# A change to a kernel

A Trainium2 kernel in raw Bass. Each change is traced through the code before it is run; then its result is given, and at the end why.

## The inputs

From the reference program:

~~~python
kernel_name = 'mk_conv_seq_d2_conv_nchw512_d00502'
_drawn_inputs = setup_inputs
def setup_inputs(seed: int = 0):
    np.random.seed(seed)
    _w = jnp.asarray
    def _rec_inputs():
        import jax
        import jax.numpy as jnp
        _gk = jax.random.key(seed)
        x = -9.26e-05 + 0.9999 * jax.random.normal(jax.random.fold_in(_gk, 1), (8, 512, 96, 96), jnp.float32)
        return x
    x = _rec_inputs()
    def _L0_conv_setup():
        import jax, jax.numpy as jnp
        import numpy as np
        N, C, H, W = (8, 512, 96, 96)
        CQK = C // 8
        NEG = -1e+30
        key = jax.random.key(seed)
        ks = jax.random.split(key, 8)
        s = 0.02
        return {'x': jax.random.normal(ks[0], (N, C, H, W), dtype=jnp.float32), 'wq': jax.random.normal(ks[1], (CQK, C), dtype=jnp.float32) * s, 'bq': jax.random.normal(ks[2], (CQK,), dtype=jnp.float32) * s, 'wk': jax.random.normal(ks[3], (CQK, C), dtype=jnp.float32) * s, 'bk': jax.random.normal(ks[4], (CQK,), dtype=jnp.float32) * s, 'wv': jax.random.normal(ks[5], (C, C), dtype=jnp.float32) * s, 'bv': jax.random.normal(ks[6], (C,), dtype=jnp.float32) * s, 'gamma': jnp.float32(0.5)}
    _L0_conv_all = _L0_conv_setup()
    _L0_conv_in = {k: v for k, v in _L0_conv_all.items() if k in ('wq', 'bq', 'wk', 'bk', 'wv', 'bv', 'gamma', )}
    del _L0_conv_all
    def _L1_conv_setup():
        import jax, jax.numpy as jnp
        import numpy as np
        import jax.scipy.linalg as jsl
        EPS = 0.001
        GROUP_SIZE = 16
        key = jax.random.key(seed)
        x = jax.random.normal(key, (32, 512, 56, 56), dtype=jnp.float32)
        return {'x': x}
    _L1_conv_all = _L1_conv_setup()
    _L1_conv_in = {k: v for k, v in _L1_conv_all.items() if k in ()}
    del _L1_conv_all
    return {
        "x": x,
        "L0_conv_wq": _L0_conv_in["wq"],
        "L0_conv_bq": _L0_conv_in["bq"],
        "L0_conv_wk": _L0_conv_in["wk"],
        "L0_conv_bk": _L0_conv_in["bk"],
        "L0_conv_wv": _L0_conv_in["wv"],
        "L0_conv_bv": _L0_conv_in["bv"],
        "L0_conv_gamma": _L0_conv_in["gamma"],
    }
def setup_inputs(seed=0):
    import zlib
    import numpy as np
    out = dict(_drawn_inputs(seed))
    spreads = {}
    factors = {'L0_conv_bq': 8.0, 'L0_conv_bk': 8.0, 'L0_conv_bv': 8.0}
    for name, (base, spread) in spreads.items():
        noise = np.random.default_rng([zlib.crc32(name.encode()), seed]).standard_normal(out[name].shape)
        drawn = base * np.exp(spread * noise) if base else spread * noise
        out[name] = jnp.asarray(drawn.astype(out[name].dtype))
    for name, factor in factors.items():
        out[name] = (out[name] * factor).astype(out[name].dtype)
    return out
~~~

## The kernel

This version passes the check below. Parts that the changes do not touch are left out, as marked.

~~~python
from contextlib import ExitStack
import numpy as np
import concourse.bass as bass
from concourse import mybir
def criss_cross_whitening_kernel(nc, x, wq_t, bq, wk_t, bk, wv_t, bv, gamma, out):
    F32 = mybir.dt.float32
    F16 = mybir.dt.float16
    F32R = mybir.dt.float32r
    ALU = mybir.AluOpType
    ACT = mybir.ActivationFunctionType
    AX = mybir.AxisListType
    N, C, H, W = x.shape
    P = 128
    HW = H * W
    D = wq_t.shape[1]
    KC = C // P
    TP = 256
    NT = HW // TP
    SUB = TP // P
    TQ = 384
    NQ = HW // TQ
    QS = 6
    R = 8
    NG = H // R
    LS = 128
    RT = 4
    NTR = 2 * H // RT
    TB = 512
    NB = HW // TB
    SB = TB // P
    GS, EPS = 16, 0.001
    GROUPS = C // GS
    BPC = P // GS
    GC = 2 * P + 2
    HALF_TOP = 2.0 ** 15
    ATT_UP = 2.0 ** 14
    QP = 6
    PX = HW // QP
    assert NG % QP == 0 and NG // 4 == 3 and NG % 6 == 0 and NQ % QS == 0 and NB % 3 == 0 and NG % 3 == 0
    assert H == W and NT % 6 == 0 and NB % 2 == 0 and NG % 4 == 0 and H % R == 0 and KC % 2 == 0
    PAIR_A = NT
    PAIR_USES = PAIR_A + KC * 2 * NG
    PAIR_READY = KC * 2 * NG
    LINES = 2 * NG
    BANK_G = NTR
    BANK_USES = BANK_G + KC * NB
    UNITS = SUB * NT
    E_FIRST = 2
    C_SPLIT = E_FIRST + QP - 2
    C_FIRST = C_SPLIT + QP
    S_TILE = C_FIRST + QP + 2
    F_TILE = S_TILE + 2
    T_FIRST = F_TILE + 1
    TPT = 4
    X_AHEAD = 2
    R_LOAD = S_TILE
    R_BIAS = R_LOAD + 3
    Y_PIECE = 3 * TB
    YP = HW // Y_PIECE
    TURN_AT, GRAM_AT = 1, 4
    VS = 6
    RES = {cc * 2 * NG + 3 * p + TURN_AT + 3 + VS: (cc + 1, p) for cc in range(1, KC - 1) for p in range(YP)}
    assert GRAM_AT + NB <= 2 * NG and 2 * NG % VS == 0
    assert T_FIRST + NTR // TPT == NT - 1 and NTR % TPT == 0 and R_BIAS + 2 * YP < NT and NG // QP == SUB
    BIASED = KC * YP
    def first_group(t):
        if E_FIRST <= t < E_FIRST + QP:
            return (t - E_FIRST) * 2
        if C_FIRST <= t < C_FIRST + QP:
            return NG + (t - C_FIRST) * 2
        return None
    SMALL = 6
    CHAIN0 = 5
    BOUNDS = 14
    x_px = x.rearrange("n (k p) h w -> n p k (h w)", p=P)
    out_px = out.rearrange("n (k p) h w -> n k p (h w)", p=P)
    v_dram = nc.dram_tensor("v_dram", [N, KC, HW, 2, P], F16)
    y_dram = nc.dram_tensor("y_dram", [N, KC, P, HW], F32)
    v_rows = v_dram[:, :, :, :, :].rearrange("n k (y x) h c -> n k x y (h c)", x=W)
    v_cols = v_dram[:, :, :, :, :].rearrange("n k (y x) h c -> n k y x (h c)", x=W)
    v_tile = v_dram[:, :, :, :, :].rearrange("n k (q s) h c -> n q k (s h c)", s=SUB)
    gram_dram = nc.dram_tensor("gram_dram", [C, GC], F32)
    wmat_dram = nc.dram_tensor("wmat_dram", [GROUPS, GS, GS], F32)
    wbias_dram = nc.dram_tensor("wbias_dram", [GROUPS, GS], F32)
    ctx = ExitStack()
    with ctx:
        def sb(name, shape):
            return ctx.enter_context(nc.sbuf_tensor(name, shape, F32))
        def sem(name):
            return ctx.enter_context(nc.semaphore(name))
# ... lines 91 to 93 left out
        wv_hi = ctx.enter_context(nc.sbuf_tensor("wv_hi", [P, KC, C], F32R))
        wv_lo = ctx.enter_context(nc.sbuf_tensor("wv_lo", [P, KC, C], F32R))
        xt = sb("xt", [P, 2, KC, TP])
        xs = ctx.enter_context(nc.sbuf_tensor("xs", [P, 2, 2, KC, P], F32R))
        vbuf = ctx.enter_context(nc.sbuf_tensor("vbuf", [P, 2 * R * 2 * P], F16))
        ytr = ctx.enter_context(nc.sbuf_tensor("ytr", [P, 2, SB, GC], F16))
        pbuf = sb("pbuf", [P, 2 * RT * H])
        pstage = pbuf[0:H, :].rearrange("p (v r i) -> p v r i", v=2, r=RT)
        ytr_slots = [ytr[:, 0, :, :], ytr[:, 1, :, :],
                     pbuf[:, :].bitcast(F16)[:, 0:SB * GC].rearrange("p (s c) -> p s c", s=SB)]
# ... lines 104 to 114 left out
        vin = [place[:, u, :].rearrange("p (r c) -> p r c", r=R) for place in (xt_halves, xs_halves, vbuf_halves) for u in range(2)]
# ... lines 116 to 126 left out
        def row_piece(part, i):
            return part[:, i * PX:(i + 1) * PX]
        def col_piece(part, i):
            return part[:, i * R * H:(i + 1) * R * H].rearrange("p (l j) -> p l j", j=H)
        def qk_line(part, l):
            return part[0:D, l * H:(l + 1) * H]
        att_lines = att[0:H, :, :].rearrange("p o (l i) -> p (o l) i", i=H)
        att_parts = att[0:H, :, :].bitcast(F16).rearrange("p o (l h i) -> p (o l) h i", h=2, i=H)
        att4 = att[0:H, :, :].rearrange("p o (l i) -> p o l i", i=H)
        acc4 = qk[:, :, :].rearrange("p u (y x) -> p u y x", x=W)
# ... lines 137 to 142 left out
        v_up, v_down, y_up, y_down, y_down2, x_top, v_top, y_top, x_col = (cst[:, i:i + 1] for i in range(12, 21))
        qk_up, e_down, qk_top = (cst[:, i:i + 1] for i in range(21, 24))
        wqk_norm, bqk_sum = cst[:, 24:25], cst[:, 25:26]
        pair = ctx.enter_context(nc.psum_tensor("pair", [P, 2, 2, 512], F32))
        bank = ctx.enter_context(nc.psum_tensor("bank", [P, 2, 512], F32))
        misc = ctx.enter_context(nc.psum_tensor("misc", [P, 2, 512], F32))
        gram_ps, stat_ps = misc[:, 0, :], misc[:, 1, :]
        def as_lines(two_banks):
            return two_banks.rearrange("p b (r i) -> p (b r) i", i=LS)[:, :, 0:H]
        agg_lines = [as_lines(pair[:, v, :, :]) for v in range(2)]
        e_lines = [as_lines(bank[:, :, :]), as_lines(misc[:, :, :])]
        turn_ps = [bank[:, 0, :], bank[:, 1, :], stat_ps[:, :]]
        consts_loaded = sem("consts_loaded")
        consts_made = sem("consts_made")
        weights_scaled = sem("weights_scaled")
# ... lines 158 to 164 left out
        pair_ready = sem("pair_ready")
        pair_free = sem("pair_free")
# ... lines 167 to 175 left out
        bank_free = sem("bank_free")
# ... lines 177 to 183 left out
        biased = sem("biased")
        v_stored = [sem(f"v_stored{u}") for u in range(2)]
        v_loaded = [sem(f"v_loaded{u}") for u in range(VS)]
        group_max = sem("group_max")
        exp_done = sem("exp_done")
        masked = sem("masked")
        sums_done = sem("sums_done")
# ... lines 191 to 212 left out
        FT = 2304
        FN = HW // FT
        FB = 384
        HFB = FT // FB // 2
        TPN = KC * FN
        FS = 4
        KEPT = 2 * FN
        TILES = N * KC * FN
# ... lines 221 to 241 left out
        def place(i):
            if i < KEPT:
                return N - 1, KC - 2 + i // FN, i % FN
            return (i - KEPT) // TPN, (i - KEPT) % TPN // FN, i % FN
        block = ctx.enter_context(nc.Block())
        @block.sync
        def _(sp):
# ... lines 249 to 256 left out
            for n in range(0, N):
                def load_x(t):
                    sp.dma_start(xt[:, t % 2, :, :], x_px[n, :, :, t * TP:(t + 1) * TP]).then_inc(x_loaded[t % 2], 16)
                for u in range(QS):
                    sp.wait_ge(pair_free, n * PAIR_USES + 2)
                    sp.dma_start(xq[:, u, :, :], x_px[n, :, :, u * TQ:(u + 1) * TQ]).then_inc(xq_loaded[u], 16)
                for a, b in ((1, 2), (2, NQ // QS)):
# ... lines 264 to 268 left out
                    if a == 1:
                        for t in range(X_AHEAD):
                            load_x(t)
                def load_residual(cc, p):
                    if cc < 2:
                        sp.wait_ge(lines_ready, n * LINES + LINES)
                    else:
                        sp.wait_ge(bank_ready, n * BANK_USES + (BANK_G + (cc - 2) * NB + p * 3 + 5))
                        sp.wait_ge(y_stored[cc % 2][p], n * (KC // 2 * 16) + 32)
                    sp.dma_start(qk[:, cc % 2, p * Y_PIECE:(p + 1) * Y_PIECE],
                                 x_px[n, :, cc, p * Y_PIECE:(p + 1) * Y_PIECE]).then_inc(acc_loaded[cc % 2][p], 16)
                for t in range(X_AHEAD, NT):
                    sp.wait_ge(xs_lo, n * UNITS + (t - 1) * SUB)
                    load_x(t)
                    if 0 <= t - R_LOAD < 2 * YP:
                        load_residual(*divmod(t - R_LOAD, YP))
                def load_v(a):
                    cc, g = divmod(a, 2 * NG)
                    if a >= VS:
                        sp.wait_ge(pair_ready, n * PAIR_READY + (a - VS + 1))
                    elif a == 2:
                        sp.wait_ge(unit_read, n * UNITS + (UNITS + 4))
                    elif a == 4:
                        for u in range(2):
                            sp.wait_ge(v_stored[u], n * (8 * NT) + (8 * NT + 16))
                    lines = (v_rows, v_cols)[g // NG][n, cc, :, g % NG * R:(g % NG + 1) * R, :]
                    sp.dma_start(vin[a % VS][0:H, :, :], lines).then_inc(v_loaded[a % VS], 16)
                sp.wait_ge(xs_lo, n * UNITS + UNITS)
                for u in range(2):
                    sp.wait_ge(v_stored[u], n * (8 * NT) + (160 + 16))
                for a in range(KC * 2 * NG):
                    load_v(a)
                    if a in RES:
                        load_residual(*RES[a])
            def load_y(n, cc, f):
                sp.dma_start(fy[:, f, :], y_dram[n, cc, :, f * FT:(f + 1) * FT]).then_inc(fy_loaded[f], 16)
            sp.wait_ge(pair_free, N * PAIR_USES + 2)
            for u in range(2):
                for p in range(YP):
# ... lines 308 to 342 left out
        def _(pool):
            pool.memset(ident[:, :], 1.0).then_inc(consts_made, 1)
            pool.memset(gram_sb[:, :, :], 0.0).then_inc(consts_made, 1)
            pool.memset(ones_sq, 1.0).then_inc(consts_made, 1)
            pool.memset(ones_row[:, :], 1.0).then_inc(consts_made, 1)
            pool.memset(off_diag[:, :], 1.0).then_inc(consts_made, 1)
            pool.wait_ge(consts_made, 5)
            pool.affine_select(out=ident[:, :], in_=ident[:, :], compare_op=ALU.is_equal, fill=0.0, base=0,
                               pattern=[[-1, P]], channel_multiplier=1).then_inc(consts_made, 1)
            pool.affine_select(out=off_diag[:, :], in_=off_diag[:, :], compare_op=ALU.not_equal, fill=0.0, base=0,
                               pattern=[[-1, H]], channel_multiplier=1).then_inc(consts_made, 1)
            pool.wait_ge(consts_made, 7)
            for n in range(0, N):
                def low_part(t, q):
                    pool.wait_ge(xs_hi, n * UNITS + t * SUB + (q + 1))
                    pool.tensor_tensor(xs[:, q, 1, :, :], xt[:, t % 2, :, q::SUB], xs[:, q, 0, :, :].bitcast(F32),
                                       ALU.subtract).then_inc(xs_lo, 1)
                def mask(g):
                    pool.wait_ge(exp_done, n * LINES + (NG + g + 1))
                    cols = att4[:, 1, g * R:(g + 1) * R, :]
                    pool.tensor_tensor(cols, cols, off_diag[:, :].unsqueeze(1).broadcast_to([H, R, H]), ALU.mult).then_inc(masked, 1)
                def stage(i):
                    if i < 2:
                        pool.wait_ge(factors, n * 2 + 2)
                    else:
                        pool.wait_ge(bank_ready, n * BANK_USES + (i - 1 + 2))
                    l = i * RT
                    pool.tensor_tensor(pstage[:, i % 2, :, :], att_lines[:, l:l + RT, :],
                                       factor[:, l:l + RT].unsqueeze(2).broadcast_to([H, RT, H]),
                                       ALU.mult).then_inc(staged, 1)
                for q in range(SUB):
                    low_part(0, q)
                for t in range(NT):
                    e, late = first_group(t), first_group(t - 1)
                    i = (t - T_FIRST) * TPT
                    if late is not None and late >= NG:
                        mask(late + 1 - NG)
                    if t + 1 < NT:
                        low_part(t + 1, 0)
                    for v in (2, 3):
                        if 0 <= i and i + v < NTR:
                            stage(i + v)
                    if e is not None and e >= NG:
                        mask(e - NG)
                    if t + 1 < NT:
                        low_part(t + 1, 1)
                    if t == F_TILE:
                        stage(0)
                        stage(1)
                    for v in (4, 5):
                        if 0 <= i and i + v < NTR:
                            stage(i + v)
        @block.scalar
        def _(act):
# ... lines 397 to 409 left out
            for n in range(0, N):
                def high_part(t, q):
                    act.wait_ge(x_loaded[t % 2], n * (NT * 8) + (t // 2 + 1) * 16)
                    act.wait_ge(unit_read, n * UNITS + t * SUB + (q + 3))
                    nc.scalar.copy(xs[:, q, 0, :, :], xt[:, t % 2, :, q::SUB]).then_inc(xs_hi, 1)
                def values_high(t):
                    u = t % 2
                    act.wait_ge(unit_read, n * UNITS + t * SUB + (SUB + 4))
                    act.wait_ge(v_stored[u], n * (8 * NT) + t // 2 * 16 + 16)
                    nc.scalar.activation(vout[:, u, :, :, 0, :].rearrange("p k s c -> p s k c"),
                                         pair[:, u, :, :].rearrange("p s (k c) -> p s k c", c=P),
                                         ACT.Identity, scale=v_up).then_inc(v_high, 1)
                def store_v(t):
                    act.wait_ge(pair_free, n * PAIR_USES + (t + 3))
                    act.dma_start(v_tile[n, t * P:(t + 1) * P, :, :],
                                  vout[:, t % 2, :, :, :, :].rearrange("p k s h c -> p k (s h c)")).then_inc(v_stored[t % 2], 16)
                def exponentials(e):
                    act.wait_ge(line_free, n * LINES + (e + 3))
                    flat = att[0:H, :, :].rearrange("p o i -> p (o i)")[:, e * R * H:(e + 1) * R * H]
                    nc.scalar.activation(flat, flat, ACT.Exp, scale=e_down[0:H, :]).then_inc(exp_done, 1)
                def turned_high(i):
                    act.wait_ge(bank_ready, n * BANK_USES + (i + 3))
                    nc.scalar.activation(att_parts[:, i * RT:(i + 1) * RT, 0, :],
                                         bank[0:H, i % 2, 0:RT * H].rearrange("p (r i) -> p r i", i=H),
                                         ACT.Copy, scale=ATT_UP).then_inc(bank_high, 1)
                def add_bias(cc, p):
                    act.wait_ge(acc_loaded[cc % 2][p], n * (KC // 2 * 16) + (cc // 2 * 16 + 16))
                    piece = qk[:, cc % 2, p * Y_PIECE:(p + 1) * Y_PIECE]
                    nc.scalar.activation(piece, piece, ACT.Identity, bias=out_bias[:, cc:cc + 1]).then_inc(biased, 1)
# ... lines 439 to 448 left out
                def qk_part(i):
                    nc.scalar.activation(row_piece(qk_hi, i), row_piece(qk_raw, i), ACT.Identity, scale=qk_up).then_inc(qk_high, 1)
                def qk_col_part(g):
                    act.wait_ge(lines_ready, n * LINES + (g + 1))
                    nc.scalar.activation(col_piece(qk_hi, g), raw_cols[:, g * R:(g + 1) * R, :],
                                         ACT.Identity, scale=qk_up).then_inc(qk_high, 1)
                def move(i, part, moved):
                    act.dma_start(moved[0:D, i * PX:(i + 1) * PX], part[D:2 * D, i * PX:(i + 1) * PX]).then_inc(keys_moved[i], 16)
                def move_high(i, o=0):
                    act.wait_ge(qk_high, n * (QP + NG) + (QP + 2 * i + 2 if o else i + 1))
                    move(i, qk_hi, k_hi)
                def move_low(i, o=0):
                    act.wait_ge(qk_low, n * (QP + NG) + (QP + 2 * i + 2 if o else i + 1))
                    move(i, qk_lo, k_lo)
# ... lines 463 to 525 left out
                for cc in range(KC):
                    cu = cc % 2
                    for p in range(YP):
                        if p == 0:
                            act.wait_ge(pair_free, n * PAIR_USES + (PAIR_A + 2 + (cc + 1) * 2 * NG))
                        act.dma_start(y_dram[n, cc, :, p * Y_PIECE:(p + 1) * Y_PIECE],
                                      qk[:, cu, p * Y_PIECE:(p + 1) * Y_PIECE]).then_inc(y_stored[cu][p], 16)
                        for u in range(3):
                            act.wait_ge(bank_ready, n * BANK_USES + (BANK_G + cc * NB + p * 3 + u + 3))
                            act.wait_ge(ytr_free[u], n * (KC * NB // 3) + (cc * NB // 3 + p + 1))
                            nc.scalar.activation(ytr_slots[u][:, :, 0:P], turn_ps[u].rearrange("p (s c) -> p s c", c=P),
                                                 ACT.Copy, scale=y_up).then_inc(bank_high, 1)
# ... lines 538 to 551 left out
            def finish_act(before, u, i, n, cc, f):
                act.wait_ge(out_stored[u], before * (16 // FS) + (i // FS + 1) * 16)
                for b in range(HFB):
                    act.wait_ge(fin_ready[0], before * HFB + (i * HFB + b + 1))
                    nc.scalar.activation(fo[:, u, 2 * b * FB:(2 * b + 1) * FB], bank[:, (i * HFB + b) % 2, 0:FB],
                                         ACT.Identity, bias=wbias[:, cc:cc + 1]).then_inc(fin_free[0], 1)
                for e in range(2):
                    act.wait_ge(fin_free[e], before * HFB + ((i + 1) * HFB + 2))
                act.dma_start(out_px[n, cc, :, f * FT:(f + 1) * FT], fo[:, u, :]).then_inc(out_stored[u], 16)
# ... lines 561 to 568 left out
        def _(dve):
            nc.vector.sem_inc(pair_free, 2)
            nc.vector.sem_inc(line_free, 2)
            nc.vector.sem_inc(bank_free, 2)
            nc.vector.sem_inc(gram_added, 1)
            nc.vector.sem_inc(fin_free[1], 2)
            steps = [0]
            def link(ins):
                steps[0] += 1
                ins.then_inc(chain, 1)
                dve.wait_ge(chain, steps[0])
# ... lines 580 to 592 left out
            for n in range(0, N):
                def values_low(t):
                    u = t % 2
                    dve.wait_ge(v_high, n * NT + t + 1)
                    for q in range(SUB):
                        last = nc.vector.scalar_tensor_tensor(
                            vout[:, u, :, q, 1, :], pair[:, u, q, :].rearrange("p (k c) -> p k c", c=P), v_up,
                            vout[:, u, :, q, 0, :], ALU.mult, ALU.subtract)
                    last.then_inc(pair_free, 1)
                def line_max(e):
                    o, g = divmod(e, NG)
                    mx = max_r if o == 0 else max_c
                    dve.wait_ge(lines_ready, n * LINES + (e + 1))
                    nc.vector.tensor_reduce(mx[:, g * R:(g + 1) * R], e_lines[e % 2][0:H], AX.X, ALU.max).then_inc(group_max, 1)
                def line_minus(e):
                    o, g = divmod(e, NG)
                    mx = max_r if o == 0 else max_c
                    dve.wait_ge(group_max, n * LINES + (e + 1))
                    nc.vector.tensor_tensor(att4[:, o, g * R:(g + 1) * R, :], e_lines[e % 2][0:H],
                                            mx[:, g * R:(g + 1) * R].unsqueeze(2).broadcast_to([H, R, H]),
                                            ALU.subtract).then_inc(line_free, 1)
                def line_sum(e):
                    o, g = divmod(e, NG)
                    if o == 0:
                        dve.wait_ge(exp_done, n * LINES + (e + 1))
                    else:
                        dve.wait_ge(masked, n * NG + (g + 1))
                    nc.vector.tensor_reduce((sum_r, sum_c)[o][:, g * R:(g + 1) * R], att4[:, o, g * R:(g + 1) * R, :],
                                            AX.X, ALU.add).then_inc(sums_done, 1)
                def qk_rest(i):
                    dve.wait_ge(qk_high, n * (QP + NG) + (i + 1))
                    nc.vector.scalar_tensor_tensor(row_piece(qk_lo, i), row_piece(qk_raw, i), qk_up,
                                                   row_piece(qk_hi, i), ALU.mult, ALU.subtract).then_inc(qk_low, 1)
                def qk_col_rest(g):
                    dve.wait_ge(qk_high, n * (QP + NG) + (QP + g + 1))
                    nc.vector.scalar_tensor_tensor(col_piece(qk_lo, g), raw_cols[:, g * R:(g + 1) * R, :], qk_up,
                                                   col_piece(qk_hi, g), ALU.mult, ALU.subtract).then_inc(qk_low, 1)
                def turned_low(i):
                    dve.wait_ge(bank_high, n * BANK_USES + (i + 1))
                    nc.vector.scalar_tensor_tensor(
                        att_parts[:, i * RT:(i + 1) * RT, 1, :], bank[0:H, i % 2, 0:RT * H].rearrange("p (r i) -> p r i", i=H), ATT_UP,
                        att_parts[:, i * RT:(i + 1) * RT, 0, :], ALU.mult, ALU.subtract).then_inc(bank_free, 1)
                def small(k, ins, base):
                    ins.then_inc(chain, 1)
                    dve.wait_ge(chain, n * (SMALL + BOUNDS) + (CHAIN0 + base + k))
# ... lines 638 to 642 left out
                dve.wait_ge(x_seen, n * NQ + NQ)
                nc.vector.tensor_reduce(x_col, xmax[:, :], AX.X, ALU.max).then_inc(bound_m, 1)
                dve.wait_ge(bound_t, n * 2 + 1)
                nc.vector.tensor_reduce(x_top[0:1, :], stat_ps[0:1, 0:P], AX.X, ALU.max).then_inc(bound_m, 1)
                dve.wait_ge(bound_t, n * 2 + 2)
                small(1, nc.vector.tensor_copy(x_top, stat_ps[:, P:P + 1]), 0)
# ... lines 649 to 669 left out
                for t in range(E_FIRST, NT):
# ... lines 671 to 701 left out
                    if t == F_TILE:
                        dve.wait_ge(stat_t, n * 2 + 2)
                        nc.vector.tensor_copy(fac_c, fac_ps).then_inc(factors, 1)
                    for v in (-2, -1, 0, 1):
                        if 0 <= i + v < NTR:
                            turned_low(i + v)
                values_low(NT - 1)
                nc.vector.memset(ytr_slots[2][:, :, 2 * P:GC], 1.0)
                def accumulate(cc, a):
                    cu = cc % 2
                    o, g = divmod(a, NG)
                    if o == 0:
                        dve.wait_ge(biased, n * BIASED + (cc * YP + g * YP // NG + 1))
                    elif g == 0:
                        dve.wait_ge(pair_free, n * PAIR_USES + (PAIR_A + 2 + (2 * cc + 1) * NG))
                    dve.wait_ge(pair_ready, n * PAIR_READY + (cc * 2 * NG + a + 1))
                    l = g * R
                    dst = acc4[:, cu, l:l + R, :] if o == 0 else acc4[:, cu, :, l:l + R]
                    part = agg_lines[a % 2] if o == 0 else agg_lines[a % 2].rearrange("p r y -> p y r")
                    nc.vector.scalar_tensor_tensor(dst, part, v_down, dst, ALU.mult, ALU.add).then_inc(pair_free, 1)
                def y_low(cc, b):
                    dve.wait_ge(bank_high, n * BANK_USES + (BANK_G + cc * NB + b + 1))
                    nc.vector.scalar_tensor_tensor(ytr_slots[b % 3][:, :, P:2 * P], turn_ps[b % 3].rearrange("p (s c) -> p s c", c=P),
                                                   y_up, ytr_slots[b % 3][:, :, 0:P], ALU.mult, ALU.subtract).then_inc(bank_free, 1)
                def gram_add(cc):
                    dve.wait_ge(ytr_free[2], n * (KC * NB // 3) + ((cc + 1) * NB // 3 + 1))
                    nc.vector.scalar_tensor_tensor(gram_sb[:, cc, 2 * P:GC], gram_ps[:, 2 * P:GC], y_down,
                                                   gram_sb[:, cc, 2 * P:GC], ALU.mult, ALU.add)
                    nc.vector.scalar_tensor_tensor(gram_sb[:, cc, 0:2 * P], gram_ps[:, 0:2 * P], y_down2,
                                                   gram_sb[:, cc, 0:2 * P], ALU.mult, ALU.add).then_inc(gram_added, 1)
                for a in range(2 * NG):
                    accumulate(0, a)
                for cc in range(1, KC):
                    for a in range(2 * NG):
                        accumulate(cc, a)
                        b = a - (TURN_AT + 1)
                        if 0 <= b < NB:
                            y_low(cc - 1, b)
                    gram_add(cc - 1)
                for b in range(NB):
                    y_low(KC - 1, b)
                gram_add(KC - 1)
            steps[0] = CHAIN0 + N * (SMALL + BOUNDS)
            INV = 1.0 / (N * HW)
# ... lines 746 to 777 left out
            def finish_dve(before, u, i, cc):
                dve.wait_ge(out_stored[u], before * (16 // FS) + (i // FS + 1) * 16)
                for b in range(HFB):
                    dve.wait_ge(fin_ready[1], before * HFB + (i * HFB + b + 1))
                    nc.vector.tensor_scalar(fo[:, u, (2 * b + 1) * FB:(2 * b + 2) * FB], pair[:, (i * HFB + b) % 2, 0, 0:FB],
                                            wbias[:, cc:cc + 1], None, ALU.add).then_inc(fin_free[1], 1)
# ... lines 784 to 791 left out
        def _(pe):
# ... lines 793 to 806 left out
            for n in range(0, N):
                def project_v(t, q):
                    if q == 0:
                        pe.wait_ge(pair_free, n * PAIR_USES + (t + 1))
                    pe.wait_ge(xs_lo, n * UNITS + t * SUB + (q + 1))
                    terms = [(xs[:, q, a, k, :], w[:, k, :]) for k in range(KC)
                             for a, w in ((1, wv_hi), (0, wv_lo), (0, wv_hi))]
                    for i, (lhs, rhs) in enumerate(terms):
                        last = nc.tensor.matmul(pair[:, t % 2, q, :], lhs, rhs, start=i == 0, stop=i == len(terms) - 1)
                    last.then_inc(unit_read, 1)
# ... lines 817 to 830 left out
                def turn_attention(i):
                    pe.wait_ge(staged, n * NTR + (i + 1))
                    pe.wait_ge(bank_free, n * BANK_USES + (i + 1))
                    for r in range(RT):
                        last = nc.tensor.transpose(bank[0:H, i % 2, r * H:(r + 1) * H], pstage[:, i % 2, r, :], ident[0:H, 0:H])
                    last.then_inc(bank_ready, 1)
                def project_qk(t, u, load):
                    pe.wait_ge(xq_loaded[u], n * (NQ // QS * 16) + load * 16)
                    pe.wait_ge(bank_free, n * BANK_USES + 2)
                    pe.wait_ge(qk_free, n * NQ + t + 1)
                    for k in range(KC):
                        last = nc.tensor.matmul(bank[:, u % 2, 0:TQ], wqk[:, k, :], xq[:, u, k, :], start=k == 0, stop=k == KC - 1)
                    last.then_inc(qk_ready, 1)
                for j in range(0, NQ // QS - 1):
                    for u in range(QS):
                        project_qk(j * QS + u, u, j + 1)
                for t in range(NQ - QS, NQ):
                    if t == NQ - 2:
                        pe.wait_ge(bound_m, n * 2 + 1)
                        nc.tensor.transpose(stat_ps[0:1, 0:P], x_col, ident[:, :]).then_inc(bound_t, 1)
                    if t == NQ - 1:
                        pe.wait_ge(bound_m, n * 2 + 2)
                        nc.tensor.matmul(stat_ps[:, P:P + 1], ones_row[:, :], x_top[0:1, :], start=True, stop=True).then_inc(bound_t, 1)
                    project_qk(t, t % QS, NQ // QS)
                pe.wait_ge(qk_free, n * NQ + (NQ + 2))
                for t in range(NT):
                    e = first_group(t)
                    i = (t - T_FIRST) * TPT
                    for q in range(SUB):
# ... lines 860 to 862 left out
                        if 0 <= i < NTR:
                            turn_attention(i + 2 * q)
                            turn_attention(i + 2 * q + 1)
                    if t == S_TILE - 1:
                        pe.wait_ge(sums_done, n * LINES + LINES)
                        nc.tensor.transpose(stat_ps[0:H, 0:H], max_c, ident[0:H, 0:H])
                        nc.tensor.transpose(stat_ps[0:H, H:2 * H], sum_c, ident[0:H, 0:H]).then_inc(stat_t, 1)
                    if t == F_TILE - 1:
                        pe.wait_ge(chain, n * (SMALL + BOUNDS) + (CHAIN0 + BOUNDS + 6))
                        nc.tensor.transpose(stat_ps[0:H, 2 * H:3 * H], fac_ct, ident[0:H, 0:H]).then_inc(stat_t, 1)
                def aggregate(cc, a):
                    v = a % VS
                    if cc == 0 and a == 0:
                        pe.wait_ge(bank_free, n * BANK_USES + (BANK_G + 2))
                    pe.wait_ge(v_loaded[v], n * (KC * 2 * NG // VS * 16) + (cc * (2 * NG // VS) + a // VS + 1) * 16)
                    pe.wait_ge(pair_free, n * PAIR_USES + (PAIR_A + cc * 2 * NG + a + 1))
                    for r in range(R):
                        for i, (vh, ah) in enumerate(((1, 0), (0, 1), (0, 0))):
                            last = nc.tensor.matmul(agg_lines[a % 2][:, r, :],
                                                    vin[v][0:H, r, vh * P:(vh + 1) * P],
                                                    att_parts[:, a * R + r, ah, :], start=i == 0, stop=i == 2)
                    last.then_inc(pair_ready, 1)
                def turn(cc, b):
                    if b == 0:
                        pe.wait_ge(pair_free, n * PAIR_USES + (PAIR_A + 2 + (cc + 1) * 2 * NG))
                    pe.wait_ge(bank_free, n * BANK_USES + (BANK_G + cc * NB + max(b, 2)))
                    for s in range(SB):
                        last = nc.tensor.transpose(turn_ps[b % 3][:, s * P:(s + 1) * P],
                                                   qk[:, cc % 2, (b * SB + s) * P:(b * SB + s + 1) * P], ident[:, :])
                    last.then_inc(bank_ready, 1)
                def products(cc, b):
                    if b == 0:
                        pe.wait_ge(gram_added, n * KC + (cc + 1))
                    pe.wait_ge(bank_free, n * BANK_USES + (BANK_G + cc * NB + b + 3))
                    for s in range(SB):
                        nc.tensor.matmul(gram_ps[:, 0:GC], ytr_slots[b % 3][:, s, 0:P], ytr_slots[b % 3][:, s, :],
                                         start=b == 0 and s == 0, stop=False, skip_group_check=True)
                        last = nc.tensor.matmul(gram_ps[:, 2 * P:GC], ytr_slots[b % 3][:, s, P:2 * P], ytr_slots[b % 3][:, s, 2 * P:GC],
                                                start=False, stop=b == NB - 1 and s == SB - 1, skip_group_check=True)
                    last.then_inc(ytr_free[b % 3], 1)
                for a in range(2 * NG):
                    aggregate(0, a)
                for cc in range(1, KC):
                    for a in range(2 * NG):
                        aggregate(cc, a)
                        if 0 <= a - TURN_AT < NB:
                            turn(cc - 1, a - TURN_AT)
                        if 0 <= a - GRAM_AT < NB:
                            products(cc - 1, a - GRAM_AT)
                turn(KC - 1, 0)
                turn(KC - 1, 1)
                for b in range(NB):
# ... lines 915 to 918 left out
            def finish(before, i, cc, src):
                for b in range(HFB):
                    for e, dst in enumerate((bank[:, (i * HFB + b) % 2, 0:FB], pair[:, (i * HFB + b) % 2, 0, 0:FB])):
                        pe.wait_ge(fin_free[e], before * HFB + (i * HFB + b + 1))
                        nc.tensor.matmul(dst, wmat[:, cc, :], src[:, (2 * b + e) * FB:(2 * b + e + 1) * FB],
                                         start=True, stop=True).then_inc(fin_ready[e], 1)
            def finish_loaded(before, i, cc, f):
                pe.wait_ge(fy_loaded[f], before * (16 // FS) + ((i - KEPT) // FS + 1) * 16)
                finish(before, i, cc, fy[:, f, :])
# ... lines 928 to 936 left out
def kernel(**inputs):
# ... lines 938 to 950 left out
    args = [nc.dram_tensor(name, a.shape, mybir.dt.from_np(a.dtype), kind="ExternalInput").ap()
            for name, a in arrays.items()]
    out = nc.dram_tensor("out", arrays["x"].shape, mybir.dt.float32, kind="ExternalOutput")
# ... lines 954 to 957 left out
~~~

## The check

Each version is built for the chip and then run in the instruction-level simulator with its race detector on. The run must end, and the outputs must be finite and agree with the reference within bounds. A version can fail by a data race, a semaphore race, a deadlock, NaN or inf, wrong values, a read of memory that it has not written, or a refusal by the build. The simulator fills memory that was never written with NaN and refuses most reads of bytes that still belong to an earlier tile.

## Change 1, to the kernel above

~~~diff
--- before.py
+++ after.py
@@ -39,8 +39,18 @@
     assert NG % QP == 0 and NG // 4 == 3 and NG % 6 == 0 and NQ % QS == 0 and NB % 3 == 0 and NG % 3 == 0
     assert H == W and NT % 6 == 0 and NB % 2 == 0 and NG % 4 == 0 and H % R == 0 and KC % 2 == 0
     PAIR_A = NT
-    PAIR_USES = PAIR_A + KC * 2 * NG
-    PAIR_READY = KC * 2 * NG
+    EARLY = {25: ((0, 0), (0, 1)), 26: ((0, 2), (0, 3)), 27: ((0, 4), (0, 5)), 28: ((0, 6), (0, 7)), 29: ((0, 8),),
+             30: ((1, 0), (1, 1)), 31: ((1, 2), (1, 3)), 32: ((1, 4), (1, 5)), 33: ((0, 9), (1, 6)), 34: ((1, 7),)}
+    EARLY_GROUPS = [group for t in sorted(EARLY) for group in EARLY[t]]
+    NE = len(EARLY_GROUPS)
+    GROUPS_LEFT = [(1, 8), (1, 9), (0, 10), (1, 10), (0, 11), (1, 11)]
+    GROUPS_LEFT += [(cc, a) for cc in range(2) for a in range(NG, 2 * NG)]
+    GROUPS_LEFT += [(cc, a) for cc in range(2, KC) for a in range(2 * NG)]
+    NA = len(GROUPS_LEFT)
+    DONE = [max(k for k, (c, a) in enumerate(GROUPS_LEFT) if c == cc) + 1 for cc in range(KC)]
+    assert sorted(EARLY_GROUPS + GROUPS_LEFT) == [(cc, a) for cc in range(KC) for a in range(2 * NG)]
+    PAIR_USES = PAIR_A + NA
+    PAIR_READY = NA
     LINES = 2 * NG
     BANK_G = NTR
     BANK_USES = BANK_G + KC * NB
@@ -57,10 +67,15 @@
     R_BIAS = R_LOAD + 3
     Y_PIECE = 3 * TB
     YP = HW // Y_PIECE
-    TURN_AT, GRAM_AT = 1, 4
     VS = 6
-    RES = {cc * 2 * NG + 3 * p + TURN_AT + 3 + VS: (cc + 1, p) for cc in range(1, KC - 1) for p in range(YP)}
-    assert GRAM_AT + NB <= 2 * NG and 2 * NG % VS == 0
+    TURNS = {DONE[0] + 1 + b // 2: ((0, b - b % 2), (0, b - b % 2 + 1)) for b in range(NB)}
+    PRODUCTS = {k + 2: blocks for k, blocks in TURNS.items()}
+    for cc in range(1, KC - 1):
+        TURNS.update({DONE[cc] + 1 + b: ((cc, b),) for b in range(NB)})
+        PRODUCTS.update({DONE[cc] + 4 + b: ((cc, b),) for b in range(NB)})
+    RES = {k + 1 + VS: (blocks[0][0] + 2, p) for p in range(YP) for k, blocks in TURNS.items()
+           if blocks[0][0] < KC - 2 and any(b == 3 * p + 2 for _, b in blocks)}
+    assert max(PRODUCTS) < NA and max(RES) < NA and NA % VS == 0 and max(EARLY) < NT
     assert T_FIRST + NTR // TPT == NT - 1 and NTR % TPT == 0 and R_BIAS + 2 * YP < NT and NG // QP == SUB
     BIASED = KC * YP
     def first_group(t):
@@ -97,6 +112,8 @@
         xs = ctx.enter_context(nc.sbuf_tensor("xs", [P, 2, 2, KC, P], F32R))
         vbuf = ctx.enter_context(nc.sbuf_tensor("vbuf", [P, 2 * R * 2 * P], F16))
         ytr = ctx.enter_context(nc.sbuf_tensor("ytr", [P, 2, SB, GC], F16))
+        vearly = ctx.enter_context(nc.sbuf_tensor("vearly", [P, R * 2 * P], F16))
+        vin_early = [ytr[:, :, :, 0:2 * P].rearrange("p u s c -> p (u s) c"), vearly[:, :].rearrange("p (r c) -> p r c", r=R)]
         pbuf = sb("pbuf", [P, 2 * RT * H])
         pstage = pbuf[0:H, :].rearrange("p (v r i) -> p v r i", v=2, r=RT)
         ytr_slots = [ytr[:, 0, :, :], ytr[:, 1, :, :],
@@ -151,6 +168,7 @@
             return two_banks.rearrange("p b (r i) -> p (b r) i", i=LS)[:, :, 0:H]
         agg_lines = [as_lines(pair[:, v, :, :]) for v in range(2)]
         e_lines = [as_lines(bank[:, :, :]), as_lines(misc[:, :, :])]
+        early_lines = as_lines(misc[:, :, :])
         turn_ps = [bank[:, 0, :], bank[:, 1, :], stat_ps[:, :]]
         consts_loaded = sem("consts_loaded")
         consts_made = sem("consts_made")
@@ -184,6 +202,9 @@
         biased = sem("biased")
         v_stored = [sem(f"v_stored{u}") for u in range(2)]
         v_loaded = [sem(f"v_loaded{u}") for u in range(VS)]
+        early_loaded = [sem(f"early_loaded{u}") for u in range(2)]
+        early_ready = sem("early_ready")
+        early_free = sem("early_free")
         group_max = sem("group_max")
         exp_done = sem("exp_done")
         masked = sem("masked")
@@ -277,29 +298,42 @@
                         sp.wait_ge(y_stored[cc % 2][p], n * (KC // 2 * 16) + 32)
                     sp.dma_start(qk[:, cc % 2, p * Y_PIECE:(p + 1) * Y_PIECE],
                                  x_px[n, :, cc, p * Y_PIECE:(p + 1) * Y_PIECE]).then_inc(acc_loaded[cc % 2][p], 16)
+                def load_early(j):
+                    cc, g = EARLY_GROUPS[j]
+                    if j >= 2:
+                        sp.wait_ge(early_ready, n * NE + (j - 1))
+                    for u in range(2):
+                        last = (3 * g + 2 - u) // 2
+                        sp.wait_ge(v_stored[u], n * (8 * NT) + (last * 16 + 32))
+                    sp.dma_start(vin_early[j % 2][0:H, :, :], v_rows[n, cc, :, g * R:(g + 1) * R, :]).then_inc(early_loaded[j % 2], 16)
                 for t in range(X_AHEAD, NT):
                     sp.wait_ge(xs_lo, n * UNITS + (t - 1) * SUB)
                     load_x(t)
                     if 0 <= t - R_LOAD < 2 * YP:
                         load_residual(*divmod(t - R_LOAD, YP))
-                def load_v(a):
-                    cc, g = divmod(a, 2 * NG)
-                    if a >= VS:
-                        sp.wait_ge(pair_ready, n * PAIR_READY + (a - VS + 1))
-                    elif a == 2:
+                    for group in EARLY.get(t - 1, ()):
+                        load_early(EARLY_GROUPS.index(group))
+                def load_v(k):
+                    cc, a = GROUPS_LEFT[k]
+                    o, g = divmod(a, NG)
+                    if k >= VS:
+                        sp.wait_ge(pair_ready, n * PAIR_READY + (k - VS + 1))
+                    elif k == 2:
                         sp.wait_ge(unit_read, n * UNITS + (UNITS + 4))
-                    elif a == 4:
+                        for u in range(2):
+                            sp.wait_ge(v_stored[u], n * (8 * NT) + (8 * NT - 16))
+                    elif k == 4:
                         for u in range(2):
                             sp.wait_ge(v_stored[u], n * (8 * NT) + (8 * NT + 16))
-                    lines = (v_rows, v_cols)[g // NG][n, cc, :, g % NG * R:(g % NG + 1) * R, :]
-                    sp.dma_start(vin[a % VS][0:H, :, :], lines).then_inc(v_loaded[a % VS], 16)
+                    lines = (v_rows, v_cols)[o][n, cc, :, g * R:(g + 1) * R, :]
+                    sp.dma_start(vin[k % VS][0:H, :, :], lines).then_inc(v_loaded[k % VS], 16)
                 sp.wait_ge(xs_lo, n * UNITS + UNITS)
                 for u in range(2):
-                    sp.wait_ge(v_stored[u], n * (8 * NT) + (160 + 16))
-                for a in range(KC * 2 * NG):
-                    load_v(a)
-                    if a in RES:
-                        load_residual(*RES[a])
+                    sp.wait_ge(v_stored[u], n * (8 * NT) + (15 * 16 + 16))
+                for k in range(NA):
+                    load_v(k)
+                    if k in RES:
+                        load_residual(*RES[k])
             def load_y(n, cc, f):
                 sp.dma_start(fy[:, f, :], y_dram[n, cc, :, f * FT:(f + 1) * FT]).then_inc(fy_loaded[f], 16)
             sp.wait_ge(pair_free, N * PAIR_USES + 2)
@@ -527,7 +561,7 @@
                     cu = cc % 2
                     for p in range(YP):
                         if p == 0:
-                            act.wait_ge(pair_free, n * PAIR_USES + (PAIR_A + 2 + (cc + 1) * 2 * NG))
+                            act.wait_ge(pair_free, n * PAIR_USES + (PAIR_A + 2 + DONE[cc]))
                         act.dma_start(y_dram[n, cc, :, p * Y_PIECE:(p + 1) * Y_PIECE],
                                       qk[:, cu, p * Y_PIECE:(p + 1) * Y_PIECE]).then_inc(y_stored[cu][p], 16)
                         for u in range(3):
@@ -569,6 +603,7 @@
         def _(dve):
             nc.vector.sem_inc(pair_free, 2)
             nc.vector.sem_inc(line_free, 2)
+            nc.vector.sem_inc(early_free, 1)
             nc.vector.sem_inc(bank_free, 2)
             nc.vector.sem_inc(gram_added, 1)
             nc.vector.sem_inc(fin_free[1], 2)
@@ -627,6 +662,25 @@
                     dve.wait_ge(qk_high, n * (QP + NG) + (QP + g + 1))
                     nc.vector.scalar_tensor_tensor(col_piece(qk_lo, g), raw_cols[:, g * R:(g + 1) * R, :], qk_up,
                                                    col_piece(qk_hi, g), ALU.mult, ALU.subtract).then_inc(qk_low, 1)
+                def accumulate_early(j):
+                    cc, g = EARLY_GROUPS[j]
+                    dve.wait_ge(biased, n * BIASED + (cc * YP + g * YP // NG + 1))
+                    dve.wait_ge(early_ready, n * NE + (j + 1))
+                    dst = acc4[:, cc, g * R:(g + 1) * R, :]
+                    nc.vector.scalar_tensor_tensor(dst, early_lines, v_down, dst, ALU.mult, ALU.add).then_inc(early_free, 1)
+                def accumulate(k):
+                    cc, a = GROUPS_LEFT[k]
+                    cu = cc % 2
+                    o, g = divmod(a, NG)
+                    if o == 0:
+                        dve.wait_ge(biased, n * BIASED + (cc * YP + g * YP // NG + 1))
+                    elif g == 0:
+                        dve.wait_ge(pair_free, n * PAIR_USES + (PAIR_A + 2 + k))
+                    dve.wait_ge(pair_ready, n * PAIR_READY + (k + 1))
+                    l = g * R
+                    dst = acc4[:, cu, l:l + R, :] if o == 0 else acc4[:, cu, :, l:l + R]
+                    part = agg_lines[k % 2] if o == 0 else agg_lines[k % 2].rearrange("p r y -> p y r")
+                    nc.vector.scalar_tensor_tensor(dst, part, v_down, dst, ALU.mult, ALU.add).then_inc(pair_free, 1)
                 def turned_low(i):
                     dve.wait_ge(bank_high, n * BANK_USES + (i + 1))
                     nc.vector.scalar_tensor_tensor(
@@ -702,23 +756,18 @@
                     if t == F_TILE:
                         dve.wait_ge(stat_t, n * 2 + 2)
                         nc.vector.tensor_copy(fac_c, fac_ps).then_inc(factors, 1)
-                    for v in (-2, -1, 0, 1):
+                    for v in (-2, -1):
                         if 0 <= i + v < NTR:
                             turned_low(i + v)
+                    for group in EARLY.get(t - 1, ())[1:]:
+                        accumulate_early(EARLY_GROUPS.index(group))
+                    for v in (0, 1):
+                        if 0 <= i + v < NTR:
+                            turned_low(i + v)
+                    for group in EARLY.get(t, ())[:1]:
+                        accumulate_early(EARLY_GROUPS.index(group))
                 values_low(NT - 1)
                 nc.vector.memset(ytr_slots[2][:, :, 2 * P:GC], 1.0)
-                def accumulate(cc, a):
-                    cu = cc % 2
-                    o, g = divmod(a, NG)
-                    if o == 0:
-                        dve.wait_ge(biased, n * BIASED + (cc * YP + g * YP // NG + 1))
-                    elif g == 0:
-                        dve.wait_ge(pair_free, n * PAIR_USES + (PAIR_A + 2 + (2 * cc + 1) * NG))
-                    dve.wait_ge(pair_ready, n * PAIR_READY + (cc * 2 * NG + a + 1))
-                    l = g * R
-                    dst = acc4[:, cu, l:l + R, :] if o == 0 else acc4[:, cu, :, l:l + R]
-                    part = agg_lines[a % 2] if o == 0 else agg_lines[a % 2].rearrange("p r y -> p y r")
-                    nc.vector.scalar_tensor_tensor(dst, part, v_down, dst, ALU.mult, ALU.add).then_inc(pair_free, 1)
                 def y_low(cc, b):
                     dve.wait_ge(bank_high, n * BANK_USES + (BANK_G + cc * NB + b + 1))
                     nc.vector.scalar_tensor_tensor(ytr_slots[b % 3][:, :, P:2 * P], turn_ps[b % 3].rearrange("p (s c) -> p s c", c=P),
@@ -729,15 +778,12 @@
                                                    gram_sb[:, cc, 2 * P:GC], ALU.mult, ALU.add)
                     nc.vector.scalar_tensor_tensor(gram_sb[:, cc, 0:2 * P], gram_ps[:, 0:2 * P], y_down2,
                                                    gram_sb[:, cc, 0:2 * P], ALU.mult, ALU.add).then_inc(gram_added, 1)
-                for a in range(2 * NG):
-                    accumulate(0, a)
-                for cc in range(1, KC):
-                    for a in range(2 * NG):
-                        accumulate(cc, a)
-                        b = a - (TURN_AT + 1)
-                        if 0 <= b < NB:
-                            y_low(cc - 1, b)
-                    gram_add(cc - 1)
+                for k in range(NA):
+                    accumulate(k)
+                    for block_done in TURNS.get(k - 1, ()):
+                        y_low(*block_done)
+                    if k + 1 in DONE[1:]:
+                        gram_add(DONE.index(k + 1) - 1)
                 for b in range(NB):
                     y_low(KC - 1, b)
                 gram_add(KC - 1)
@@ -853,6 +899,16 @@
                         nc.tensor.matmul(stat_ps[:, P:P + 1], ones_row[:, :], x_top[0:1, :], start=True, stop=True).then_inc(bound_t, 1)
                     project_qk(t, t % QS, NQ // QS)
                 pe.wait_ge(qk_free, n * NQ + (NQ + 2))
+                def aggregate_early(j):
+                    cc, g = EARLY_GROUPS[j]
+                    pe.wait_ge(bank_free, n * BANK_USES + (g * R // RT + R // RT + 2))
+                    pe.wait_ge(early_loaded[j % 2], n * (NE // 2 * 16) + (j // 2 + 1) * 16)
+                    pe.wait_ge(early_free, n * NE + (j + 1))
+                    for r in range(R):
+                        for i, (vh, ah) in enumerate(((1, 0), (0, 1), (0, 0))):
+                            last = nc.tensor.matmul(early_lines[:, r, :], vin_early[j % 2][0:H, r, vh * P:(vh + 1) * P],
+                                                    att_parts[:, g * R + r, ah, :], start=i == 0, stop=i == 2)
+                    last.then_inc(early_ready, 1)
                 for t in range(NT):
                     e = first_group(t)
                     i = (t - T_FIRST) * TPT
@@ -863,6 +919,8 @@
                         if 0 <= i < NTR:
                             turn_attention(i + 2 * q)
                             turn_attention(i + 2 * q + 1)
+                        for group in EARLY.get(t, ())[q:q + 1]:
+                            aggregate_early(EARLY_GROUPS.index(group))
                     if t == S_TILE - 1:
                         pe.wait_ge(sums_done, n * LINES + LINES)
                         nc.tensor.transpose(stat_ps[0:H, 0:H], max_c, ident[0:H, 0:H])
@@ -870,21 +928,22 @@
                     if t == F_TILE - 1:
                         pe.wait_ge(chain, n * (SMALL + BOUNDS) + (CHAIN0 + BOUNDS + 6))
                         nc.tensor.transpose(stat_ps[0:H, 2 * H:3 * H], fac_ct, ident[0:H, 0:H]).then_inc(stat_t, 1)
-                def aggregate(cc, a):
-                    v = a % VS
-                    if cc == 0 and a == 0:
+                def aggregate(k):
+                    cc, a = GROUPS_LEFT[k]
+                    v = k % VS
+                    if k == 0:
                         pe.wait_ge(bank_free, n * BANK_USES + (BANK_G + 2))
-                    pe.wait_ge(v_loaded[v], n * (KC * 2 * NG // VS * 16) + (cc * (2 * NG // VS) + a // VS + 1) * 16)
-                    pe.wait_ge(pair_free, n * PAIR_USES + (PAIR_A + cc * 2 * NG + a + 1))
+                    pe.wait_ge(v_loaded[v], n * (NA // VS * 16) + (k // VS + 1) * 16)
+                    pe.wait_ge(pair_free, n * PAIR_USES + (PAIR_A + k + 1))
                     for r in range(R):
                         for i, (vh, ah) in enumerate(((1, 0), (0, 1), (0, 0))):
-                            last = nc.tensor.matmul(agg_lines[a % 2][:, r, :],
+                            last = nc.tensor.matmul(agg_lines[k % 2][:, r, :],
                                                     vin[v][0:H, r, vh * P:(vh + 1) * P],
                                                     att_parts[:, a * R + r, ah, :], start=i == 0, stop=i == 2)
                     last.then_inc(pair_ready, 1)
                 def turn(cc, b):
                     if b == 0:
-                        pe.wait_ge(pair_free, n * PAIR_USES + (PAIR_A + 2 + (cc + 1) * 2 * NG))
+                        pe.wait_ge(pair_free, n * PAIR_USES + (PAIR_A + 2 + DONE[cc]))
                     pe.wait_ge(bank_free, n * BANK_USES + (BANK_G + cc * NB + max(b, 2)))
                     for s in range(SB):
                         last = nc.tensor.transpose(turn_ps[b % 3][:, s * P:(s + 1) * P],
@@ -900,15 +959,16 @@
                         last = nc.tensor.matmul(gram_ps[:, 2 * P:GC], ytr_slots[b % 3][:, s, P:2 * P], ytr_slots[b % 3][:, s, 2 * P:GC],
                                                 start=False, stop=b == NB - 1 and s == SB - 1, skip_group_check=True)
                     last.then_inc(ytr_free[b % 3], 1)
-                for a in range(2 * NG):
-                    aggregate(0, a)
-                for cc in range(1, KC):
-                    for a in range(2 * NG):
-                        aggregate(cc, a)
-                        if 0 <= a - TURN_AT < NB:
-                            turn(cc - 1, a - TURN_AT)
-                        if 0 <= a - GRAM_AT < NB:
-                            products(cc - 1, a - GRAM_AT)
+                for k in range(NA):
+                    aggregate(k)
+                    if k < DONE[1]:
+                        for cc, b in PRODUCTS.get(k, ()):
+                            products(cc, b)
+                    for cc, b in TURNS.get(k, ()):
+                        turn(cc, b)
+                    if k >= DONE[1]:
+                        for cc, b in PRODUCTS.get(k, ()):
+                            products(cc, b)
                 turn(KC - 1, 0)
                 turn(KC - 1, 1)
                 for b in range(NB):
~~~

### Trace

1. Hunks in order.
   - Constants: EARLY, GROUPS_LEFT, DONE, PAIR_USES and PAIR_READY.
   - TURNS, PRODUCTS, RES.
   - SBUF `vearly`, and `vin_early` over `ytr`; `early_lines` over both `misc` banks.
   - Semaphores `early_loaded`, `early_ready`, `early_free`.
   - SP: `load_early`, and `load_v` with new order and waits.
   - ACT: the y store's `pair_free` target.
   - DVE: `early_free` seed, `accumulate_early`, `accumulate(k)`, the split of turned_low, the final loop.
   - PE: `aggregate_early`, `aggregate(k)`, `turn`, the final loop.

2. Constants: NT=36, NG=12, KC=4, NTR=48, NB=18, YP=6, T_FIRST=23, SUB=2. EARLY_GROUPS has 18 entries: (0,0) to (0,9) and (1,0) to (1,7). GROUPS_LEFT has 6+24+48 = 78, so NA=78 and NA%6=0. DONE is 18, 30, 54, 78. PAIR_USES is 114, even, so the `k % 2` halves stay aligned. The assertions hold: the largest PRODUCTS key is 54+4+17 = 75, and the RES keys end at 55 (31+17+7).

3. Early buffers. `vin_early[0]` merges u (stride 4*258) and s (stride 258, count 4) into 8 rows of 256, leaving columns 256:258, the ones, untouched. Could it overwrite `ytr` still read by image n-1's products? load_early(0) sits after `sp.wait_ge(xs_lo, n * UNITS + (t - 1) * SUB)` with t=26. That needs tile projections of image n, issued by PE after those products; the Trainium skill's TensorE page states that MATMULs complete in program order. ACT's later write into `ytr` follows turn(0,0) on PE. Both orders hold.

4. Early reuse. Load j waits `early_ready` at j-1, meaning aggregate j-2 has read the slot. Each slot takes 9 loads per image, matching `NE // 2 * 16` = 144. `early_free` starts at 1, and aggregate j waits n*18+j+1, so accumulate j-1 has drained `misc`. Counts agree.

5. Does `early_lines` clobber `misc` data in use? The fac_ps copy at t=22 precedes turned_low(0) on the DVE, and aggregate_early(0) waits `bank_free` for turned_low(1). Group g asks 2g+4, which is blocks 0..2g+1: exactly its 8 attention lines. The turn and products of cc 0 come after `pair_free` reaches DONE[0], past every early accumulate in DVE order. Nothing is open there.

6. Early store counts. The wait `t // 2 * 16 + 16` in values_high, before slot reuse, fixes the base at 16: after tile t is stored its parity reads t//2*16+32. Group g covers 768 pixels, tiles 3g to 3g+2. `last = (3 * g + 2 - u) // 2` gives, for g=0, 1 and 0 (tiles 2 and 1); for g=7, 11 and 11 (tiles 22 and 23). Those are exact.

7. Bias and deadlock. The pieces (0,0) to (1,5) are loaded at SP t=20 to 31, and R_BIAS=23 places the additions about three tiles later, so group (1,0) at t=30 needs piece 6, expected at t=29; the ACT call itself is left out. At PE t=26 the first aggregate needs accumulate j=1, which DVE does in its own t=26 pass after turned_low(10) and (11), whose turns PE issued at t=25. The trailing `values_low(NT - 1)` indicates the loop handles t-1, so no cycle shows. SP loads EARLY[25] at its t=26, after the wait for tile 24's xs_lo. No stall.

8. `accumulate` columns: k=6 starts (0,12) after `pair_free` PAIR_A+2+6; k=18 starts (1,12). The early row accumulates preceded those increments on the DVE, whose queue the PSUM page calls strict FIFO, as values_low already needs for its unsignalled first half. The inputs are one PSUM tensor and one SBUF tensor, which is legal.

9. `load_v`, k=0 and 1: (1,8) uses tiles 24–26, (1,9) tiles 27–29. The wait is 15*16+16 = 256, index 14, tiles 28 and 29 stored. That closes exactly.

10. `load_v`, k=2 and 3: groups (0,10) and (1,10), rows 80–87, pixels 7680–8447, tiles 30, 31, 32. The wait is `n * (8 * NT) + (8 * NT - 16)` = 272, and 272 = 15*16+32, so only tiles 30 and 31 are known stored. Tile 32, parity 0, needs 16*16+32 = 288. The formula of load_early agrees: (32-0)//2 = 16, giving 288.

11. Does another wait cover tile 32? `unit_read` at UNITS+4 means project_v(35,1) is finished. That waited `pair_free` 36, so values_low through tile 33 is done; values_high(33) and (32) waited the stores of tiles 31 and 30. values_low(32) done means store_v(32) may be issued, not landed. The wait that proves tile 32 landed is in values_high(34), at 17*16+16 = 288. project_v(35) also needs high_part(35,1) on ACT. Were values_high(34) ahead of that on ACT, the order would be transitive; ACT's loop is left out. The DVE handling tile t-1 in pass t, with x prepared one tile ahead (Pool's low_part(t + 1)), points to high_part(35) ahead of values_high(34). On the printed lines nothing orders the store with the read.

12. In the former order a=2 and 3 were groups 2 and 3, tiles 6 to 11, under a wait covering tiles to 19; the full wait at a=4 served the rest. So the exposure is new. The store is issued on the ACT queue, the load on SP; the DMA page says nothing orders DMAs across engines and only the full semaphore count shows landing. The k==4 wait, 304, comes two loads too late.

13. Remaining: the last loop. At k=21 PE does products(0,0), (0,1), then turn 4 and 5; turn 5 needs y_low(2), which DVE does after accumulate(21); y_low(3) needs products(0,0), already issued. gram_add(0) follows k=29, where the last cc 0 products also sit. The RES keys 27, 28, 30, 31, 33, 34 load cc 2 before k=30 needs its first piece, and no cycle appears. `vearly` adds 4096 bytes per partition; the total cannot be formed.

14. Ranking: the certain arithmetic gap is step 10. Loads k=2 and 3 read tile 32's part of `v_dram` while store_v(32) is ordered by no printed wait, in image 0 already. A data race in DRAM is the expected first failure; the residual doubt is the unseen ACT order, and the space total.

Verdict before the run: it fails with a data race (chance of passing: 17 in 100).

### Result

The version failed with a data race.

~~~text
RaceCondition: Single-core race (core 0)
READ(v_dram) without proper synchronization with prior op WRITE(v_dram) that updates v_stored0 to 288, but this READ only waited on v_stored0 >= 272. Both are SDMA packets (numbered per (queue, engine) ring, over the whole run, in the order their producers registered them): prior is packets on HWDGE queue of Activation (qActDynamicHW) engines 0,1,2,3,4,5,6,7,8,9,10,11,12,13,14,15 (#56 on engine 0); current is packets on HWDGE queue of SP (qSPDynamicHW) engines 0,1,2,3,4,5,6,7,8,9,10,11,12,13,14,15 (#100 on engine 0): different DMA queues, and nothing but a waited semaphore orders packets acros [cut]
Prior Instruction I-6546 : ACT DMACopy wait:S[pair_free]>=35 out=[dt.float16@v_dram_set+2097152:[[512, 128], [2359296, 4], [1, 512]]] in=[dt.float16@vbuf_set:[[4096, 128], [512, 4], [1, 512]]] queue=qActDynamicHW mode=Copy oob_is_err=True cce_op=AluOpType.bypass single_packet=False ant_dge_precooked=True  update:S[v_stored0]+=16
Current Instruction I-298 :  SP DMACopy wait:S[v_stored1]>=272 out=[dt.float16@xs_set:[[4096, 96], [256, 8], [1, 256]]] in=[dt.float16@v_dram_set+1966080:[[256, 96], [24576, 8], [1, 256]]] queue=qSPDynamicHW mode=Copy oob_is_err=True cce_op=AluOpType.bypass single_packet=False ant_dge_precooked=True  update:S[v_loaded2]+=16
~~~

## Trying a fix

Step 10 found this fault. The READ is `load_v(2)`, group (0, 10), offset 1966080 = 7680 * 256; the WRITE is tile 32's store, offset 2097152 = 32 * 65536. It brings `v_stored0` to 288 against the waited 272; the current line's `v_stored1` 272 covers tile 31.

~~~diff
--- before.py
+++ after.py
@@ -322,5 +322,5 @@
                         sp.wait_ge(unit_read, n * UNITS + (UNITS + 4))
                         for u in range(2):
-                            sp.wait_ge(v_stored[u], n * (8 * NT) + (8 * NT - 16))
+                            sp.wait_ge(v_stored[u], n * (8 * NT) + (8 * NT - 16 * u))
                     elif k == 4:
                         for u in range(2):
~~~

The wait becomes 288 for parity 0 and 272 for parity 1, so tiles 30, 31 and 32 have landed before loads 2 and 3. The waits for loads 0, 1, 4 and 5 already match their tiles. Store 32 depends on no load that follows it, so no cycle appears, and no space is added. What remains is a fault hidden behind this one, in the reordered final loop or in the left-out ACT lines. Chance of passing: 86 in 100.

The patched version passed the check.

The pass confirms that the missing order lay in the wait at `k == 2`, and the final loop raised no further error in the simulator; the patched version was not run on a chip. The patch cures the fault without surplus order: 288 and 272 are the counts for tiles 32 and 31. It gives up only the overlap of loads 2 and 3 with the landing of tile 32's store. No other printed wait needs mending.

## Why change 1 failed

The deciding rule is the one that the Trainium skill's DMA page gives: neither a queue nor an engine orders a DMA's read after an earlier DMA's write, and only the completion semaphore's full count shows that the data landed. A chip could be harmed: if the store lands late, the load picks up old bytes of `v_dram`.

The trace in hindsight. The forecast before the first run was right, and by the real cause. Step 10 decided it, and step 14's placing in image 0 agrees with the offsets, which lie inside the first image. A recount confirms NA=78, DONE 18, 30, 54, 78, the 256 of step 9 and the 304 of step 12.

Step 11 rested in part on ACT's left-out loop and inferred its order; the result settles that no other wait covers tile 32. Step 7 also leaned on a left-out ACT call for the bias, and step 14 left the space total open; the patched version leaves both untouched and passes in the simulator.

To carry over. When a change reorders loads that read back stored tiles, recompute for each load the last stored tile it touches on each semaphore's parity, and compare that tile's count with the highest count already waited for at that load. Where it falls short, some other wait must prove that the store has landed.
